# A change to a kernel

A Trainium2 kernel in raw Bass. Each change is traced through the code before it is run; then its result is given, and at the end why.

## The inputs

From the reference program:

~~~python
kernel_name = 'mk_macaron_d1_jaxref_r4_1d248c'
_drawn_inputs = setup_inputs
def setup_inputs(seed: int=0):
    np.random.seed(seed)
    _w = jnp.asarray
    def _L0_attn_setup():
        import jax, jax.numpy as jnp
        import numpy as np
        import math
        B, S, D = (4, 512, 256)
        H = 16
        HD = D // H
        DL = 64
        LAMBDA_DECAY = 0.01
        key = jax.random.key(seed)
        ks = jax.random.split(key, 8)
        sc = lambda fan_in: 1.0 / math.sqrt(fan_in)
        return {'x': jax.random.normal(ks[0], (B, S, D), dtype=jnp.float32), 'W_q': jax.random.normal(ks[1], (D, D), dtype=jnp.float32) * sc(D), 'W_k': jax.random.normal(ks[2], (D, D), dtype=jnp.float32) * sc(D), 'W_v': jax.random.normal(ks[3], (D, D), dtype=jnp.float32) * sc(D), 'W_o': jax.random.normal(ks[4], (D, D), dtype=jnp.float32) * sc(D), 'W_down_kv': jax.random.normal(ks[5], (D, DL), dtype=jnp.float32) * sc(D), 'W_up_k': jax.random.normal(ks[6], (DL, D), dtype=jnp.float32) * sc(DL), 'W_up_v': jax.random.normal(ks[7], (DL, D), dtype=jnp.float32) * sc(DL)}
    _L0_attn_in = _L0_attn_setup()
    def _L0_ffn_setup():
        import jax, jax.numpy as jnp
        import numpy as np
        EMBED = 256
        NUM_EXPERTS = 8
        TOP_K = 2
        key = jax.random.key(seed)
        ks = jax.random.split(key, 6)
        scale = EMBED ** (-0.5)
        return {'x': jax.random.normal(ks[0], (4, 1024, EMBED), jnp.float32), 'router_w': jax.random.normal(ks[1], (EMBED, NUM_EXPERTS), jnp.float32) * scale, 'router_b': jnp.zeros((NUM_EXPERTS,), jnp.float32), 'we_gate': jax.random.normal(ks[2], (NUM_EXPERTS, EMBED, EMBED), jnp.float32) * scale, 'we_up': jax.random.normal(ks[3], (NUM_EXPERTS, EMBED, EMBED), jnp.float32) * scale, 'we_down': jax.random.normal(ks[4], (NUM_EXPERTS, EMBED, EMBED), jnp.float32) * scale}
    _L0_ffn_in = _L0_ffn_setup()
    _d = {'L0_attn_x': _L0_attn_in['x'], 'L0_attn_W_q': _L0_attn_in['W_q'], 'L0_attn_W_k': _L0_attn_in['W_k'], 'L0_attn_W_v': _L0_attn_in['W_v'], 'L0_attn_W_o': _L0_attn_in['W_o'], 'L0_attn_W_down_kv': _L0_attn_in['W_down_kv'], 'L0_attn_W_up_k': _L0_attn_in['W_up_k'], 'L0_attn_W_up_v': _L0_attn_in['W_up_v'], 'L0_ffn_router_w': _L0_ffn_in['router_w'], 'L0_ffn_router_b': _L0_ffn_in['router_b'], 'L0_ffn_we_gate': _L0_ffn_in['we_gate'], 'L0_ffn_we_up': _L0_ffn_in['we_up'], 'L0_ffn_we_down': _L0_ffn_in['we_down']}
    _x0 = _d['L0_attn_x']
    _d['L0_attn_x'] = jax.random.normal(jax.random.fold_in(jax.random.key(seed), 1), (16, 1024, 256), dtype=_x0.dtype)
    del _x0
    return _d
def setup_inputs(seed=0):
    import zlib
    import numpy as np
    out = dict(_drawn_inputs(seed))
    spreads = {'L0_ffn_router_b': (0.0, 0.1)}
    factors = {}
    for name, (base, spread) in spreads.items():
        noise = np.random.default_rng([zlib.crc32(name.encode()), seed]).standard_normal(out[name].shape)
        drawn = base * np.exp(spread * noise) if base else spread * noise
        out[name] = jnp.asarray(drawn.astype(out[name].dtype))
    for name, factor in factors.items():
        out[name] = (out[name] * factor).astype(out[name].dtype)
    return out
~~~

## The kernel

This version passes the check below. Parts that the changes do not touch are left out, as marked.

~~~python
import concourse.bass as bass
from concourse import mybir
from contextlib import ExitStack
import numpy as np
F32 = mybir.dt.float32
BF16 = mybir.dt.bfloat16
F32R = mybir.dt.float32r
I32 = mybir.dt.int32
U32 = mybir.dt.uint32
ACT = mybir.ActivationFunctionType
ALU = mybir.AluOpType
AX = mybir.AxisListType
D = 256
S = 1024
H = 16
HD = 16
DL = 64
E = 8
LAM = 0.01
EPS = 1e-5
NS = 10
FAR = (float(np.exp(LAM * S / 4)), float(np.exp(-LAM * S / 4)))
NP = 12
NR = 3
class Queue:
    def __init__(self, sem):
        self.sem, self.n, self.items, self.seen, self.hold = sem, 0, [], {}, []
    def do(self, f, *after, mark=True):
        waits = []
        after, self.hold = [*self.hold, *after], []
        for tok in after:
            if tok is None:
                continue
            s, v, key = tok
            if self.seen.get(key, 0) < v:
                self.seen[key] = v
                waits.append((s, v))
        tok = None
        if mark:
            self.n += 1
            tok = (self.sem, self.n, id(self.sem))
        self.items.append((waits, f, (self.sem, 1) if mark else None))
        return tok
    def dma(self, stream, out, in_, *after):
        self.do(lambda e: e.dma_start(out, in_), *after, mark=False)
        waits, f, _ = self.items[-1]
        self.items[-1] = (waits, f, (stream.sem, 16))
        return stream.count()
    def last(self):
        return (self.sem, self.n, id(self.sem)) if self.n else None
    def run(self, eng):
        for waits, f, inc in self.items:
            for s, v in waits:
                eng.wait_ge(s, v)
            ins = f(eng)
            if inc:
                ins.then_inc(*inc)
class Stream:
    def __init__(self, sem):
        self.sem, self.n = sem, 0
    def count(self):
        self.n += 16
        return self.last()
    def last(self):
        return (self.sem, self.n, id(self.sem)) if self.n else None
class Core:
    def __init__(self, nc, ctx):
        self.nc, self.ctx, self.streams = nc, ctx, []
        self.pe, self.dve, self.act, self.pool, self.sp = (
            Queue(self.sem(n)) for n in ("s_pe", "s_dve", "s_act", "s_pool", "s_sp"))
        ps = ctx.enter_context(nc.psum_tensor("psum", [128, 4096], F32))
        self.bank = [ps[:, 512 * i:512 * i + 512] for i in range(8)]
        self.A = self.bank[0:4]
        self.T = self.bank[4:7]
        self.V = self.bank[7]
        self.a_n = 0
        self.a_free = [None] * len(self.A)
    def sem(self, name):
        return self.ctx.enter_context(self.nc.semaphore(name))
    def stream(self, name):
        self.streams.append(Stream(self.sem(name)))
        return self.streams[-1]
    def unit(self, fill, use):
        self.empty(*self.filled(fill), use)
    def filled(self, fill):
        i = self.a_n % len(self.A)
        self.a_n += 1
        return i, fill(self.A[i], self.a_free[i])
    def empty(self, i, tok, use):
        self.a_free[i] = use(self.A[i], tok)
    def meet(self):
        at = [q.last() for q in (self.pe, self.dve, self.act, self.pool, self.sp)]
        at += [s.last() for s in self.streams]
        for q in (self.pe, self.dve, self.act, self.pool, self.sp):
            q.hold = at
    def mm(self, out, lhsT, rhs, *after, start=True, stop=True, mark=True):
        return self.pe.do(lambda e: e.matmul(out, lhsT, rhs, start=start, stop=stop), *after, mark=mark)
    def tr(self, out, in_, ident, *after, mark=True):
        return self.pe.do(lambda e: e.transpose(out, in_, ident), *after, mark=mark)
CAP = 16512
CB = CAP // 128
NBLK = 264
HALVES = ((0, 0), (0, 1), (1, 0)) * 2
class Ring:
    def __init__(self, banks):
        self.banks, self.n, self.free = banks, 0, [None] * len(banks)
    def take(self):
        i = self.n % len(self.banks)
        self.n += 1
        return i, self.banks[i], self.free[i]
def moe(c, NT, xin, out, xs, ys, cst, w, begin, tag, tables=None):
    nc, pe, dve, act, pool, sp = c.nc, c.pe, c.dve, c.act, c.pool, c.sp
    ctx = ExitStack()
    def sb(name, shape, dt=F32):
        return ctx.enter_context(nc.sbuf_tensor(tag + name, shape, dt))
    wgu = [sb(f"wgu{i}", [128, 2, E * 512], F32R) for i in range(2)]
    wdn = [sb(f"wdn{i}", [128, 2, E * D], F32R) for i in range(2)]
    wst = sb("wst", [128, 2, 2, D])
    rw = sb("rw", [128, 2, E])
    rb = sb("rb", [128, E])
    ident = sb("ident", [128, 128])
    tri = sb("tri", [128, 128], BF16)
    ones = sb("ones", [128, 128], BF16)
    trif = sb("trif", [128, 128])
    misc = sb("misc", [128, 8 + 8 + 1])
    iota8, ecap, iotap = misc[:, 0:8], misc[:, 8:16], misc[:, 16:17]
    jf = sb("jf", [1, NBLK])
    zero = sb("zero", [128, D])
    P = sb("P", [128, NT, 2])
    EX = sb("EX", [128, NT, 2])
    M = sb("M", [128, NT, 2])
    XB, Z = 8, 4
    X = sb("X", [128, XB, 4, D])
# ... lines 134 to 140 left out
    m8 = sb("m8", [128, Z, 4, 8])
    i8 = sb("i8", [128, Z, 4, 8], U32)
    OH = sb("OH", [128, Z, 4, 2, E])
    O = sb("O", [128, Z, 4, E], BF16)
    base = sb("base", [128, 2, E])
    rk = sb("rk", [128, Z, 4, E])
    pr = sb("pr", [128, Z, 4, 2, E])
    idx = sb("idx", [128, XB, 4, 2], U32)
    s_w, s_pad = (c.stream(tag + n) for n in ("w", "pad"))
    s_ld = [c.stream(f"{tag}ld{i}") for i in range(XB)]
    s_sc = [c.stream(f"{tag}sc{i}") for i in range(XB)]
    def dv(f, *after):
        return dve.do(f, *after)
    ldc = None
    for dst, src in ((ident[:], cst["ident"]), (trif[:], cst["tri"]), (misc[:], cst["misc"]), (jf[:], cst["jf"]),
                     (rw[:], w["rw"].rearrange("(k p) n -> p k n", p=128)),
                     (rb[:], w["rb"].rearrange("(o n) -> o n", o=1).to_broadcast([128, E]))):
        ldc = sp.dma(s_w, dst, src, *begin)
    k1 = dv(lambda e: e.tensor_copy(tri[:], trif[:]), ldc)
    k2 = dv(lambda e: e.memset(ones[:], 1.0))
    k3 = dv(lambda e: e.memset(zero[:], 0.0))
    bt = dv(lambda e: e.tensor_copy(base[:, 0, :], ecap), ldc)
    setup = bt
    xv = xin.rearrange("(g t p) d -> g p t d", p=128, t=4)
    ov = None if tables else out.rearrange("(g t p) d -> g p t d", p=128, t=4)
    NG = NT // 4
    ring = Ring(c.bank)
    okd = {}
    scat = {}
    loads = {}
    def load(g):
        loads[g] = sp.dma(s_ld[g % XB], X[:, g % XB], xv[g], scat.get(g - XB))
    for g in range(min(XB, NG)):
        load(g)
    tb = {}
    bts = [bt]
    def route(g):
        z, xb = g % Z, g % XB
        zb = g % 2
        pz = tb.get(g - Z)
        for t in range(4):
            a = dv(lambda e, t=t, z=z, xb=xb: e.bn_stats(st[:, z, t, :], X[:, xb, t, :]), loads[g], pz)
        for t in range(4):
            a2 = dv(lambda e, t=t, z=z: e.bn_aggr(mv[:, z, t, :], st[:, z, t, :]), a)
        a = dv(lambda e, z=z: e.tensor_scalar_add(ve[:, z, :], mv[:, z, :, 1], EPS), a2)
        yield
        q = act.do(lambda e, z=z: e.activation(sq[:, z, :], ve[:, z, :], ACT.Sqrt), a, pz)
        yield
        a = dv(lambda e, z=z: e.reciprocal(rs[:, z, :], sq[:, z, :]), q)
        a = dv(lambda e, z=z: e.tensor_tensor(sq[:, z, :], rs[:, z, :], rs[:, z, :], ALU.mult), a)
        a = dv(lambda e, z=z: e.tensor_tensor(sq[:, z, :], sq[:, z, :], ve[:, z, :], ALU.mult), a)
        a = dv(lambda e, z=z: e.tensor_scalar(sq[:, z, :], sq[:, z, :], -0.5, 1.5, ALU.mult, ALU.add), a)
        a = dv(lambda e, z=z: e.tensor_tensor(rs[:, z, :], rs[:, z, :], sq[:, z, :], ALU.mult), a)
        for t in range(4):
# ... lines 195 to 210 left out
        okd[g] = tok
        yield
        a = ring.free[i] = dv(lambda e, z=z, bank=bank: e.tensor_tensor(
            lg[:, z], bank[:, 0:32].rearrange("p (t e) -> p t e", t=4),
            rb[:].rearrange("p (o e) -> p o e", o=1).to_broadcast([128, 4, E]), ALU.add), tok)
        for t in range(4):
            b1 = dv(lambda e, t=t, z=z: e.max(m8[:, z, t, :], lg[:, z, t, :]), a)
        for t in range(4):
            b2 = dv(lambda e, t=t, z=z: e.max_index(i8[:, z, t, :], m8[:, z, t, :], lg[:, z, t, :]), b1)
        dv(lambda e, z=z, g=g: e.tensor_copy(M[:, 4 * g:4 * g + 4, :], m8[:, z, :, 0:2]), b1)
        b3 = dv(lambda e, z=z, g=g: e.tensor_copy(EX[:, 4 * g:4 * g + 4, :], i8[:, z, :, 0:2]), b2)
        b4 = dv(lambda e, z=z, g=g: e.tensor_tensor(
            OH[:, z], EX[:, 4 * g:4 * g + 4, :].rearrange("p t (k o) -> p t k o", o=1).to_broadcast([128, 4, 2, E]),
            iota8.rearrange("p (a b e) -> p a b e", a=1, b=1).to_broadcast([128, 4, 2, E]), ALU.is_equal), b3)
        b5 = dv(lambda e, z=z: e.tensor_tensor(O[:, z], OH[:, z, :, 0, :], OH[:, z, :, 1, :], ALU.add), b4, tb.get(("pe", g - Z)))
        yield
        i, bank, free = ring.take()
        r4 = bank[:, 0:32].rearrange("p (t e) -> p t e", t=4)
        c.mm(r4, tri[:], O[:, z], b5, free, k1, k2, start=True, stop=False)
        for t in range(3):
            c.mm(r4[:, t + 1:4, :], ones[:], O[:, z, t:t + 1, :].to_broadcast([128, 3 - t, E]), start=False, stop=(t == 2))
        for t in range(4):
            tok = c.mm(bank[:, 32:40], ones[:], O[:, z, t, :], start=(t == 0), stop=(t == 3))
        tb[("pe", g)] = tok
        yield
        b6 = dv(lambda e, z=z, zb=zb, r4=r4: e.tensor_tensor(
            rk[:, z], r4, base[:, zb].rearrange("p (o e) -> p o e", o=1).to_broadcast([128, 4, E]), ALU.add), tok, bts[0])
        bts[0] = ring.free[i] = dv(lambda e, zb=zb, bank=bank: e.tensor_tensor(base[:, 1 - zb], base[:, zb], bank[:, 32:40], ALU.add),
                               b6)
        b7 = dv(lambda e, z=z: e.tensor_tensor(
            pr[:, z], OH[:, z], rk[:, z].rearrange("p t (o e) -> p t o e", o=1).to_broadcast([128, 4, 2, E]), ALU.mult), b6)
        b8 = dv(lambda e, z=z, g=g: e.tensor_reduce(P[:, 4 * g:4 * g + 4, :], pr[:, z], op=ALU.add, axis=AX.X), b7)
        b9 = dv(lambda e, g=g, xb=xb: e.tensor_copy(idx[:, xb], P[:, 4 * g:4 * g + 4, :]), b8, scat.get(g - XB))
        tb[g] = b9
        for t in range(4):
            for k in range(2):
                pool.do(lambda e, t=t, k=k, xb=xb: e.indirect_dma_start(
                    xs, bass.IndirectOffsetOnAxis(ap=idx[:, xb, t, k:k + 1], axis=0), X[:, xb, t, :], None),
                    b9, k3, *(begin if g == 0 else ()), mark=False)
                wts, f, _ = pool.items[-1]
                pool.items[-1] = (wts, f, (s_sc[xb].sem, 16))
                scat[g] = s_sc[xb].count()
    s_ws = [c.stream(f"{tag}ws{i}") for i in range(2)]
    wfree = [None, None]
    wl = None
    def high(i, ld, dst):
        return act.do(lambda e: e.activation(dst[0], wst[:, i], ACT.Copy), ld)
    def low(i, hi, dst):
        lo = dv(lambda e: e.tensor_tensor(dst[1], wst[:, i], dst[0].bitcast(F32), ALU.subtract), hi)
        wfree[i] = lo
        return lo
# ... lines 262 to 266 left out
    def weights():
        def fetch(i):
            return sp.dma(s_ws[i % 2], wst[:, i % 2], shares[i][0].rearrange("(k p) n -> p k n", p=128), wfree[i % 2], *begin)
        nxt = fetch(0)
        for i, (_s, dst) in enumerate(shares):
            ld, nxt = nxt, None
            if wlow:
                wlow.pop()()
            if i + 1 < len(shares):
                nxt = fetch(i + 1)
            hi = high(i % 2, ld, dst)
            wlow.append(lambda i=i, hi=hi, dst=dst: low(i % 2, hi, dst))
            yield
        wlow.pop()()
    wgen = weights()
    live = {}
    for g in range(NG + 4):
        while len(loads) < NG and len(loads) - XB in scat:
            load(len(loads))
        if g < NG:
            live[g] = route(g)
        for back, steps in ((4, 1), (2, 2), (3, 2), (1, 1), (0, 2)):
            if 0 <= g - back < NG:
                for _s in range(steps):
                    next(live[g - back], None)
        next(wgen, None)
    for _s in wgen:
        pass
    wl = dve.last()
    bt = bts[0]
    zf = NG % 2
    cnt = sb("cnt", [128, E])
    nbi = sb("nbi", [128, E], I32)
    nb = sb("nb", [128, E])
    bend = sb("bend", [128, E])
    ysh = sb("ysh", [128, E])
    dl = sb("dl", [128, E])
    tot = sb("tot", [128, 1])
    padf = sb("padf", [128, E])
    padi = sb("padi", [128, E], U32)
    jt = sb("jt", [1, 4, NBLK])
    tabE = sb("tabE", [1, NBLK], I32)
    tabR = sb("tabR", [1, NBLK], I32)
    G = sb("G", [128, NT, 2])
    T1 = sb("T1", [128, NT, 2])
    yi = sb("yi", [128, NT, 2], U32)
    a = dv(lambda e: e.tensor_scalar(padf[:], base[:, zf], iotap, None, ALU.add), bt)
    padr = dv(lambda e: e.tensor_copy(padi[:], padf[:]), a)
    for x in range(E):
        pool.do(lambda e, x=x: e.indirect_dma_start(
            xs, bass.IndirectOffsetOnAxis(ap=padi[:, x:x + 1], axis=0), zero[:], None), padr, mark=False)
        wts, f, _ = pool.items[-1]
        pool.items[-1] = (wts, f, (s_pad.sem, 16))
        pads = s_pad.count()
    scattered = [s.last() for s in s_sc] + [pads]
    a = dv(lambda e: e.tensor_tensor(cnt[:], base[:, zf], ecap, ALU.subtract), bt)
    a = dv(lambda e: e.tensor_scalar_add(cnt[:], cnt[:], 127.0), a)
    a = dv(lambda e: e.tensor_copy(nbi[:], cnt[:]), a)
    a = dv(lambda e: e.tensor_single_scalar(nbi[:], nbi[:], 7, ALU.arith_shift_right), a)
    a = dv(lambda e: e.tensor_copy(nb[:], nbi[:]), a)
    a = dv(lambda e: e.tensor_copy(bend[:, 0:1], nb[:, 0:1]), a)
    for x in range(1, E):
        a = dv(lambda e, x=x: e.tensor_tensor(bend[:, x:x + 1], bend[:, x - 1:x], nb[:, x:x + 1], ALU.add), a)
    dv(lambda e: e.tensor_scalar_add(tot[:], bend[:, E - 1:E], -1.0), a)
    a = dv(lambda e: e.tensor_tensor(ysh[:], bend[:], nb[:], ALU.subtract), a)
    a = dv(lambda e: e.tensor_scalar_mul(ysh[:], ysh[:], 128.0), a)
    a = dv(lambda e: e.tensor_tensor(ysh[:], ysh[:], ecap, ALU.subtract), a)
    a = dv(lambda e: e.tensor_scalar(dl[:], nb[:], -1.0, float(CB), ALU.mult, ALU.add), a)
    a = dv(lambda e: e.tensor_scalar(jt[:, 0], jf[:], tot[0:1, :], None, ALU.min), a)
    dv(lambda e: e.tensor_copy(jt[:, 2], jt[:, 0]), a)
    a = dv(lambda e: e.memset(jt[:, 1], 0.0))
    for x in range(E - 1):
        a = dv(lambda e, x=x: e.tensor_scalar(jt[:, 3], jt[:, 0], bend[0:1, x:x + 1], None, ALU.is_ge), a)
        dv(lambda e: e.tensor_tensor(jt[:, 1], jt[:, 1], jt[:, 3], ALU.add), a)
        a = dv(lambda e, x=x: e.scalar_tensor_tensor(jt[:, 2], jt[:, 3], dl[0:1, x:x + 1], jt[:, 2], ALU.mult, ALU.add), a)
        a = dve.last()
    dv(lambda e: e.tensor_scalar_mul(jt[:, 3], jt[:, 2], 1.0), a)
    a = dve.last()
    dv(lambda e: e.tensor_copy(tabE[:], jt[:, 1]), a)
    tabs = dv(lambda e: e.tensor_copy(tabR[:], jt[:, 3]), a)
    after = {}
    def results():
        a = tabs
        for x in range(E):
            a = dv(lambda e, x=x: e.tensor_scalar(T1[:], EX[:], float(x), ysh[:, x:x + 1], ALU.is_equal, ALU.mult), a, dve.last())
            a = dv(lambda e: e.tensor_tensor(P[:], P[:], T1[:], ALU.add), a)
        rows = dv(lambda e: e.tensor_copy(yi[:], P[:]), a)
        a = dv(lambda e: e.tensor_tensor(G[:, :, 1], M[:, :, 1], M[:, :, 0], ALU.subtract), a)
        a = act.do(lambda e: e.activation(G[:, :, 1], G[:, :, 1], ACT.Exp), a)
        a = dv(lambda e: e.tensor_scalar(T1[:, :, 0], G[:, :, 1], 2.0, 2.0, ALU.mult, ALU.add), a, rows)
        a = dv(lambda e: e.reciprocal(G[:, :, 0], T1[:, :, 0]), a)
        gates = dv(lambda e: e.tensor_tensor(G[:, :, 1], G[:, :, 1], G[:, :, 0], ALU.mult), a)
        after["rows"], after["gates"] = rows, gates
        if tables:
            sp.dma(s_w, tables[0], yi[:], rows)
            sp.dma(s_w, tables[1], G[:], gates)
    NX, NYB = 8, 6
    xb_ = X[:].rearrange("p a b d -> p (a b) d")
    xg, yb, sg, hb = xb_[:, 0:NX], xb_[:, NX:NX + NYB], xb_[:, 14:16], xb_[:, 16:18]
    xgT = sb("xgT", [128, 3, 2, 256], F32R)
    hT = sb("hT", [128, 2, 2, 256], F32R)
    s_xg = [c.stream(f"{tag}xg{i}") for i in range(NX)]
    s_yo = [c.stream(f"{tag}yo{i}") for i in range(NYB)]
    bk = c.bank
    tx = Ring([bk[0], bk[1]])
# ... lines 372 to 377 left out
    dwn = {}
    ydone = {}
    pe_regs = {}
    quiet = [tabs, act.last(), pe.last(), *scattered]
    def xload(j):
        def f(e):
            r = e.value_load(tabR[0:1, j:j + 1], min_val=0, max_val=8 * CB - 1)
            return e.dma_start(xg[:, j % NX], xs[bass.ds(r * 128, 128), :])
        sp.do(f, tabs, *quiet, n_tr.get(j - NX), mark=False)
        wts, f, _ = sp.items[-1]
        sp.items[-1] = (wts, f, (s_xg[j % NX].sem, 16))
        xl[j] = s_xg[j % NX].count()
    def trx(j):
        i, bank, free = tx.take()
        for k in range(2):
            tok = c.tr(bank[:, 128 * k:128 * k + 128], xg[:, j % NX, 128 * k:128 * k + 128], ident[:], xl[j], free, *quiet)
        n_tr[j] = tok
        hi = act.do(lambda e: e.activation(xgT[:, j % 3, 0], bank[:, 0:256], ACT.Copy), tok, gud.get(j - 3))
        tx.free[i] = xtd[j] = dv(lambda e: e.tensor_tensor(
            xgT[:, j % 3, 1], bank[:, 0:256], xgT[:, j % 3, 0].bitcast(F32), ALU.subtract), hi, gud.get(j - 3))
    def gate_up(j):
        def f(e):
            r = e.value_load(tabE[0:1, j:j + 1], min_val=0, max_val=E - 1)
            rE[j] = r
            return None
        pe.do(f, tabs, mark=False)
        i, bank, free = gu.take()
        for k, (p, q) in enumerate(HALVES):
            tok = pe.do(lambda e, k=k, p=p, q=q, bank=bank: e.matmul(
                bank, xgT[:, j % 3, p, 128 * (k // 3):128 * (k // 3) + 128], wgu[q][:, k // 3, bass.ds(rE[j] * 512, 512)],
                start=(k == 0), stop=(k == 5)), xtd[j], free, wl)
        gud[j] = tok
        a = act.do(lambda e: e.activation(sg[:, j % 2], bank[:, 0:256], ACT.Silu), tok, hd.get(j - 2), quiet[2])
        hd[j] = gu.free[i] = dv(lambda e: e.tensor_tensor(hb[:, j % 2], sg[:, j % 2], bank[:, 256:512], ALU.mult), a,
                                trh.get(j - 2))
    def trh_(j):
        i, bank, free = th.take()
        for k in range(2):
            tok = c.tr(bank[:, 128 * k:128 * k + 128], hb[:, j % 2, 128 * k:128 * k + 128], ident[:], hd[j], free)
        trh[j] = tok
        hi = dv(lambda e: e.tensor_copy(hT[:, j % 2, 0], bank[:, 0:256]), tok, dwn.get(j - 2))
        th.free[i] = htd[j] = dv(lambda e: e.tensor_tensor(
            hT[:, j % 2, 1], bank[:, 0:256], hT[:, j % 2, 0].bitcast(F32), ALU.subtract), hi)
    def down(j):
        i, bank, free = yk.take()
        for k, (p, q) in enumerate(HALVES):
            tok = pe.do(lambda e, k=k, p=p, q=q, bank=bank: e.matmul(
                bank[:, 0:D], hT[:, j % 2, p, 128 * (k // 3):128 * (k // 3) + 128], wdn[q][:, k // 3, bass.ds(rE[j] * D, D)],
                start=(k == 0), stop=(k == 5)), htd[j], free)
        dwn[j] = tok
        eng = act
        cp = lambda e: e.activation(yb[:, j % NYB], bank[:, 0:D], ACT.Copy)
        a = yk.free[i] = eng.do(cp, tok, s_yo[j % NYB].last())
        ydone[j] = sp.dma(s_yo[j % NYB], ys[128 * j:128 * j + 128, :], yb[:, j % NYB], a)
    NB = min(NBLK, 2 * NT + 8)
    for j in range(min(NX, NB)):
        xload(j)
    trx(0)
    trx(1)
    for j in range(NB + 2):
        if j < NB:
            gate_up(j)
        if j == 4:
            results()
        if 1 <= j < NB + 1:
            trh_(j - 1)
        if j + 2 < NB:
            trx(j + 2)
        if j >= 2:
            down(j - 2)
        if j + NX < NB:
            xload(j + NX)
    if tables:
        ctx.close()
        return [s.last() for s in (s_w, *s_yo)]
    yall = [s.last() for s in s_yo]
    quiet = [dve.last(), act.last(), pe.last()]
    CBF = 3
    Xc = X[:, 0:CBF]
    Y = sb("Y", [128, CBF, 8, D])
    s_cl = [c.stream(f"{tag}cl{i}") for i in range(CBF)]
    s_cg = [c.stream(f"{tag}cg{i}") for i in range(CBF)]
    s_co = [c.stream(f"{tag}co{i}") for i in range(CBF)]
    last = {}
    for g in range(NG):
        z = g % CBF
        ld = sp.dma(s_cl[z], Xc[:, z], xv[g], *quiet, *yall, s_co[z].last())
        for t in range(4):
            for k in range(2):
                pool.do(lambda e, t=t, k=k, g=g, z=z: e.indirect_dma_start(
                    Y[:, z, 2 * t + k, :], None, ys[0:128 * NB, :],
                    bass.IndirectOffsetOnAxis(ap=yi[:, 4 * g + t, k:k + 1], axis=0)), *yall, after["rows"], last.get(g - CBF), mark=False)
                wts, f, _ = pool.items[-1]
                pool.items[-1] = (wts, f, (s_cg[z].sem, 16))
                got = s_cg[z].count()
        for t in range(4):
            a = dv(lambda e, t=t, z=z, g=g: e.scalar_tensor_tensor(
                Xc[:, z, t], Y[:, z, 2 * t], G[:, 4 * g + t, 0:1], Xc[:, z, t], ALU.mult, ALU.add), ld, got, after["gates"])
        for t in range(4):
            a2 = dv(lambda e, t=t, z=z, g=g: e.scalar_tensor_tensor(
                Xc[:, z, t], Y[:, z, 2 * t + 1], G[:, 4 * g + t, 1:2], Xc[:, z, t], ALU.mult, ALU.add), a)
        last[g] = a2
        sp.dma(s_co[z], ov[g], Xc[:, z], a2)
    ctx.close()
    return [s.last() for s in s_co]
def attention(c, B, x0, ys, tables, x1, x2, parts, mdram, cst, w):
    nc, pe, dve, act, pool, sp = c.nc, c.pe, c.dve, c.act, c.pool, c.sp
    ctx = ExitStack()
    def sb(name, shape, dt=F32):
        return ctx.enter_context(nc.sbuf_tensor("at_" + name, shape, dt))
    qst = sb("qst", [99, NS, 2, S], BF16)
    kst = sb("kst", [99, NS, 2, S], BF16)
    P = sb("P", [128, NP, 512])
    NSD = 40
    Sd = sb("Sd", [128, NSD, 128])
    V = sb("V", [128, 2, 8, H, 17])
    XR = sb("XR", [128, 8, D])
# ... lines 495 to 498 left out
    OT = sb("OT", [128, 8, D])
    OF = sb("OF", [128, 2, 512])
# ... lines 501 to 533 left out
    def fold(a):
        return a.rearrange("(k p) n -> p k n", p=128)
# ... lines 536 to 547 left out
        def fill(bank, free, i=i):
            for j in range(2):
                t = c.tr(bank[:, 128 * j:128 * j + 128], wk[:, i, 128 * j:128 * j + 128], ident[:],
                         wsum, loaded, free)
            return t
        def use(bank, tok, i=i):
            fT[i] = dve.do(lambda e: e.tensor_copy(
                Ou[:, 0].rearrange("p (j i q) -> p j i q", j=2, i=2)[:, :, i, :],
                bank[:, 0:256].rearrange("p (j q) -> p j q", j=2)), tok, wsum)
            return fT[i]
        c.unit(fill, use)
    def fill_wkv(bank, free):
        for i in range(2):
            for j in range(2):
                t = c.mm(bank[:, i * DL:(i + 1) * DL], Ou[:, 0, 256 * j + 128 * i:256 * j + 128 * i + 128],
                         wd[:, j, :], fT[0], fT[1], free, start=(j == 0), stop=(j == 1))
        return t
    def use_wkv(bank, tok):
        return dve.do(lambda e: e.tensor_copy(wkv[:], bank[:, 0:128].rearrange("p (k n) -> p k n", k=2)), tok)
    c.unit(fill_wkv, use_wkv)
    setup = dve.last()
# ... lines 569 to 572 left out
    xl = {}
    def xload(b, *after):
        sp.dma(s_x, XR[:], x0[b].rearrange("(t p) d -> p t d", p=128), *after)
        sp.dma(s_x, yib[:], tables[0][:, 8 * b:8 * b + 8, :], added.get(b - 1))
        xl[b] = sp.dma(s_x, gab[:], tables[1][:, 8 * b:8 * b + 8, :], added.get(b - 1))
        return xl[b]
    added, x1s = {}, {}
    rows = xT[:].rearrange("p k (t d) -> p (k t) d", d=D)
    def combine(b):
        ld = xload(b) if b == 0 else xl[b]
        for half in range(2):
            for t in range(4):
                for k in range(2):
                    pool.do(lambda e, t=t, k=k, half=half: e.indirect_dma_start(
                        rows[:, 2 * t + k, :], None, ys,
                        bass.IndirectOffsetOnAxis(ap=yib[:, 4 * half + t, k:k + 1], axis=0)),
                        ld, prepd.get(b - 1), added.get(b), mark=False)
                    wts, f, _ = pool.items[-1]
                    pool.items[-1] = (wts, f, (s_y.sem, 16))
                    got = s_y.count()
            for _s in range(20):
                yield
            a = None
            for k in range(2):
                for t in range(4):
                    tt = 4 * half + t
                    a = dve.do(lambda e, t=t, tt=tt, k=k: e.scalar_tensor_tensor(
                        XR[:, tt, :], rows[:, 2 * t + k, :], gab[:, tt, k:k + 1], XR[:, tt, :], ALU.mult, ALU.add),
                        got, ld, dve.last() if k and not t else None)
                    if t == 3:
                        yield
            added[b] = a
        x1s[b] = sp.dma(s_x1, x1[b].rearrange("(t p) d -> p t d", p=128), XR[:], added[b])
        for _s in range(3):
            yield
# ... lines 608 to 616 left out
        a2 = act.do(lambda e: e.activation(sq[:], ve[:], ACT.Sqrt), a)
# ... lines 618 to 633 left out
                def fill(bank, free, ch=ch, k=k):
                    for t in range(4):
                        tok = c.tr(bank[:, 128 * t:128 * t + 128], XR[:, 4 * ch + t, 128 * k:128 * k + 128],
                                   ident[:], xn, free)
                    return tok
                def use(bank, tok, ch=ch, k=k):
                    xTd[ch] = act.do(lambda e: e.activation(xT[:, k, 512 * ch:512 * ch + 512], bank[:], ACT.Copy),
                                     tok, added[b], prepd.get(b - 1))
                    return xTd[ch]
# ... lines 643 to 647 left out
            def fill(bank, free, ch=ch):
                for k in range(2):
                    tok = c.mm(bank[0:DL, :], wkv[:, k, :], xT[:, k, 512 * ch:512 * ch + 512], xTd[ch], setup, free,
                               start=(k == 0), stop=(k == 1))
                return tok
            def use(bank, tok, ch=ch):
                latd[ch] = act.do(lambda e: e.activation(lat[:, 512 * ch:512 * ch + 512], bank[0:DL, :], ACT.Copy), tok)
                return latd[ch]
# ... lines 656 to 669 left out
                    def use(bank, tok):
                        prev = st_pool.get("q")
                        for v in range(2):
                            st_pool["f"] = act.do(lambda e, v=v, far=far: e.activation(
                                qf[:, v], bank[:], ACT.Copy, scale=far[v]), tok, prev)
                        return st_pool["f"]
# ... lines 676 to 700 left out
            def fill(bank, free):
                for j in range(2):
                    t = 2 * t2 + j
                    tok = c.mm(bank[:, 256 * j:256 * j + 256], lat[:, 128 * t:128 * t + 128], wuv[:], latd[t // 4], free)
                return tok
            def use(bank, tok):
                vdone[b] = act.do(lambda e, t2=t2, b=b: e.activation(
                    V[:, b % 2, 2 * t2:2 * t2 + 2, :, 0:16],
                    bank[:].rearrange("p (t h d) -> p t h d", t=2, h=H), ACT.Copy), tok, vread.get(b - 2))
                return vdone[b]
# ... lines 711 to 718 left out
    NH = B * H
# ... lines 720 to 797 left out
        def turn():
            def fill(bank, free):
                mt = c.tr(bank[0:8, 0:128], m[:, z, :], ident[:], mdone[n], free)
                mreadpe[n] = mt
                return mt
            def use(bank, tok):
                t0[0] = dve.do(lambda e: e.tensor_scalar_mul(mT[:, y], bank[0:8, 0:128], -1.0), tok)
                return t0[0]
            c.unit(fill, use)
        def split():
            t1 = dve.do(lambda e: e.tensor_copy(mp[:, y, 0, :], mT[:, y]), t0[0], wrote.get(n - 2))
            t2 = dve.do(lambda e: e.tensor_tensor(mT[:, y], mT[:, y], mp[:, y, 0, :], ALU.subtract), t1)
            t3 = dve.do(lambda e: e.tensor_copy(mp[:, y, 1, :], mT[:, y]), t2)
            t0[1] = dve.do(lambda e: e.tensor_tensor(mp[:, y, 2, :], mT[:, y], mp[:, y, 1, :], ALU.subtract), t3)
        def send():
            wrote[n] = sp.dma(s_m[y], mdram[z], mp[:, y], t0[1], mrow.get(n - 4))
            for v in range(2):
                mrow[n] = sp.dma(s_mr[s], qst[96:99, s, v, :].rearrange("c (t q) -> c t q", q=128),
                                 mdram[z].rearrange("t c q -> c t q"), wrote[n], free_of(n))
        return [turn, split, send]
    def free_of(n):
        return tdone[(n - NS) // 4] if n >= NS else None
# ... lines 820 to 875 left out
    def normed(g, qh, ev):
        b = g // 4
        def fill(bank, free):
            for t in range(4):
                tok = c.tr(bank[:, 128 * t:128 * t + 128], Ou[:, qh, 128 * t:128 * t + 128], ident[:], ev, free)
            wfold[("o", qh)] = tok
            oread.add((g + 1, qh))
            return tok
# ... lines 884 to 897 left out
        resl = {}
        def resload(tt):
            r = tt % NR
            resl[tt] = sp.dma(s_res[r], res[:, r, :], x1[b, 128 * tt:128 * tt + 128, :], x1s[b], s_yr[r].last())
        for tt in range(NR):
# ... lines 903 to 905 left out
                def fill(bank, free):
                    for t in range(4):
                        tok = c.tr(bank[:, 128 * t:128 * t + 128], OT[:, 4 * ch + t, 128 * k:128 * k + 128],
                                   ident[:], otd, free)
                    wfold["otr"] = tok
                    return tok
                def use(bank, tok):
                    wfold["of"] = act.do(lambda e, k=k: e.activation(OF[:, k, :], bank[:], ACT.Copy), tok, wfold.get("pj"))
                    return wfold["of"]
# ... lines 915 to 920 left out
                def fill(bank, free):
                    for k in range(2):
                        tok = c.mm(bank[:, 0:D], OF[:, k, 128 * t:128 * t + 128], wo[:, k, :], wfold["of"], free,
                                   start=(k == 0), stop=(k == 1))
                    wfold["pj"] = tok
                    return tok
                def use(bank, tok):
                    rr = dve.do(lambda e, r=r: e.tensor_tensor(res[:, r, :], bank[:, 0:D], res[:, r, :], ALU.add), tok, ld)
                    sp.dma(s_yr[r], x2[b, 128 * tt:128 * tt + 128, :], res[:, r, :], rr)
                    return rr
# ... lines 931 to 937 left out
        for _ in work:
# ... lines 939 to 946 left out
    LEAD = 8
    ahead = [(f(b), 64 * (4 * b - back) + at) for b in range(1, B) for f, back, at in ((combine, 6, 0), (prep, 5, -8))]
    def advance():
        if next(ahead[0][0], 1) == 1:
            ahead.pop(0)
    while sdone[0] < min(2 * (32 + LEAD), 16 * NH):
        next(ss)
        if ahead:
            advance()
    step = 0
    for g in t_stream():
        if step % 64 in (4, 16, 28, 44) and g and nf < NH:
            while nf // H not in pdone:
                advance()
            fill_stack(nf)
            nf += 1
        due = len(ahead) and step >= ahead[0][1]
        next(ss, None)
        if due and step % 8 not in (1, 3, 5):
            advance()
        elif late_work and (step % 4 == 1 or not due) and next(late_work[0], 1) == 1:
            late_work.pop(0)
        step += 1
    for _ in ss:
        pass
    for w_ in late_work:
        for _ in w_:
            pass
    ctx.close()
    return [s.last() for s in s_yr]
def consts():
    t = np.arange(S, dtype=np.float64) - (S / 4 - 0.5)
    i = np.arange(128, dtype=np.float64)
    e = np.arange(E, dtype=np.float32)
    misc = np.concatenate([np.tile(e, (128, 1)), np.tile(e * CAP, (128, 1)), i[:, None]], 1).astype(np.float32)
    return {
        "tri": (i[:, None] < i[None, :]).astype(np.float32),
        "misc": misc,
        "jf": np.arange(NBLK, dtype=np.float32)[None, :],
        "ident": np.eye(128, dtype=np.float32),
        "decn": np.tile(np.exp(-LAM * t[:512]).astype(np.float32), (128, 1)),
        "decp": np.tile(np.exp(LAM * t[:512]).astype(np.float32), (128, 1)),
        "dm": np.exp(np.minimum(0.0, 2 * LAM * (i[:, None] - i[None, :]))).astype(np.float32),
    }
_INS = ['L0_attn_x', 'L0_attn_W_q', 'L0_attn_W_k', 'L0_attn_W_v', 'L0_attn_W_o', 'L0_attn_W_down_kv', 'L0_attn_W_up_k',
        'L0_attn_W_up_v', 'L0_ffn_router_w', 'L0_ffn_router_b', 'L0_ffn_we_gate', 'L0_ffn_we_up', 'L0_ffn_we_down']
_ROUTE = ("ident", "tri", "misc", "jf")
def program(nc, a, cst, out):
    B = 16
    x, wq, wk, wv, wo, wdn, wuk, wuv, rw, rb, eg, eu, ed = a
    with ExitStack() as ctx:
        c = Core(nc, ctx)
        x1 = nc.dram_tensor("x1", [B, S, D], F32).ap()
        x2 = nc.dram_tensor("x2", [B, S, D], F32).ap()
        xs = nc.dram_tensor("xs", [E * CAP, D], F32).ap()
        ys = nc.dram_tensor("ys", [NBLK * 128, D], F32).ap()
        parts = nc.dram_tensor("parts", [2, 2, H, 3, HD, 2, S], BF16).ap()
        mdram = nc.dram_tensor("mdram", [4, 8, 3, 128], BF16).ap()
        tables = [nc.dram_tensor(f"table{i}", [128, B * S // 128, 2], dt).ap() for i, dt in enumerate((U32, F32))]
        we = {"rw": rw, "rb": rb, "g": eg, "u": eu, "d": ed}
        wa = {"q": wq, "k": wk, "v": wv, "o": wo, "down": wdn, "upk": wuk, "upv": wuv}
        def flat(t):
            return t.rearrange("b s d -> (b s) d")
        moe(c, B * S // 128, flat(x), None, xs, ys, cst, we, [], "m1", tables)
        c.meet()
        attention(c, B, x, ys, tables, x1, x2, parts, mdram, cst, wa)
        c.meet()
        moe(c, B * S // 128, flat(x2), flat(out), xs, ys, cst, we, [], "m2")
        ends = [s.last() for s in c.streams if s.n]
        block = ctx.enter_context(nc.Block())
        @block.sync
        def _(e):
            c.sp.run(e)
            for sem, n, _k in ends:
                e.wait_ge(sem, n)
        @block.scalar
        def _(e):
            c.act.run(e)
        @block.vector
        def _(e):
            c.dve.run(e)
        @block.tensor
        def _(e):
            c.pe.run(e)
        @block.gpsimd
        def _(e):
            c.pool.run(e)
def kernel(**inputs):
    import concourse.bacc as _bacc
    from concourse.bass_utils import run_bass_kernel_spmd as _run
    nc = _bacc.Bacc("TRN2", target_bir_lowering=False, num_devices=1)
    arrays, args = {}, []
    for name in _INS:
        v = np.ascontiguousarray(inputs[name])
        arrays[f"in_{name}"] = v
        args.append(nc.dram_tensor(f"in_{name}", v.shape, mybir.dt.from_np(v.dtype), kind="ExternalInput").ap())
    cst = {}
    for name, v in consts().items():
        arrays[f"const_{name}"] = v
        cst[name] = nc.dram_tensor(f"const_{name}", v.shape, F32, kind="ExternalInput").ap()
    out = nc.dram_tensor("out", (16, S, D), F32, kind="ExternalOutput").ap()
# ... lines 1048 to 1051 left out
~~~

## The check

Each version is built for the chip and then run in the instruction-level simulator with its race detector on. The run must end, and the outputs must be finite and agree with the reference within bounds. A version can fail by a data race, a semaphore race, a deadlock, NaN or inf, wrong values, a read of memory that it has not written, or a refusal by the build. The simulator fills memory that was never written with NaN and refuses most reads of bytes that still belong to an earlier tile.

## Change 1, to the kernel above

~~~diff
--- before.py
+++ after.py
@@ -97,9 +97,8 @@
         return self.pe.do(lambda e: e.matmul(out, lhsT, rhs, start=start, stop=stop), *after, mark=mark)
     def tr(self, out, in_, ident, *after, mark=True):
         return self.pe.do(lambda e: e.transpose(out, in_, ident), *after, mark=mark)
-CAP = 16512
-CB = CAP // 128
-NBLK = 264
+NBLK = 272
+XROWS = 16 * (8192 + 128)
 HALVES = ((0, 0), (0, 1), (1, 0)) * 2
 class Ring:
     def __init__(self, banks):
@@ -108,9 +107,12 @@
         i = self.n % len(self.banks)
         self.n += 1
         return i, self.banks[i], self.free[i]
-def moe(c, NT, xin, out, xs, ys, cst, w, begin, tag, tables=None):
+def moe(c, NT, xin, out, xs, ys, cst, w, begin, tag, tables=None, H=1):
     nc, pe, dve, act, pool, sp = c.nc, c.pe, c.dve, c.act, c.pool, c.sp
     ctx = ExitStack()
+    CB = NT // H + 1
+    CAP = 128 * CB
+    NR_ = H * E
     def sb(name, shape, dt=F32):
         return ctx.enter_context(nc.sbuf_tensor(tag + name, shape, dt))
     wgu = [sb(f"wgu{i}", [128, 2, E * 512], F32R) for i in range(2)]
@@ -122,8 +124,10 @@
     tri = sb("tri", [128, 128], BF16)
     ones = sb("ones", [128, 128], BF16)
     trif = sb("trif", [128, 128])
-    misc = sb("misc", [128, 8 + 8 + 1])
-    iota8, ecap, iotap = misc[:, 0:8], misc[:, 8:16], misc[:, 16:17]
+    misc = sb("misc", [128, 17])
+    iota8, region, iotap = misc[:, 0:8], misc[:, 0:NR_], misc[:, 16:17]
+    first = sb("first", [128, NR_])
+    fin = sb("fin", [128, NR_])
     jf = sb("jf", [1, NBLK])
     zero = sb("zero", [128, D])
     P = sb("P", [128, NT, 2])
@@ -159,8 +163,8 @@
     k1 = dv(lambda e: e.tensor_copy(tri[:], trif[:]), ldc)
     k2 = dv(lambda e: e.memset(ones[:], 1.0))
     k3 = dv(lambda e: e.memset(zero[:], 0.0))
-    bt = dv(lambda e: e.tensor_copy(base[:, 0, :], ecap), ldc)
-    setup = bt
+    fs = dv(lambda e: e.tensor_scalar_mul(first[:], region, float(CAP)), ldc)
+    bt = dv(lambda e: e.tensor_copy(base[:, 0, :], first[:, 0:E]), fs)
     xv = xin.rearrange("(g t p) d -> g p t d", p=128, t=4)
     ov = None if tables else out.rearrange("(g t p) d -> g p t d", p=128, t=4)
     NG = NT // 4
@@ -237,6 +241,11 @@
             rk[:, z], r4, base[:, zb].rearrange("p (o e) -> p o e", o=1).to_broadcast([128, 4, E]), ALU.add), tok, bts[0])
         bts[0] = ring.free[i] = dv(lambda e, zb=zb, bank=bank: e.tensor_tensor(base[:, 1 - zb], base[:, zb], bank[:, 32:40], ALU.add),
                                b6)
+        if (g + 1) % (NG // H) == 0:
+            part = (g + 1) // (NG // H)
+            bts[0] = dv(lambda e: e.tensor_copy(fin[:, E * part - E:E * part], base[:, 1 - zb]), bts[0])
+            if part < H:
+                bts[0] = dv(lambda e: e.tensor_copy(base[:, 1 - zb], first[:, E * part:E * part + E]), bts[0])
         b7 = dv(lambda e, z=z: e.tensor_tensor(
             pr[:, z], OH[:, z], rk[:, z].rearrange("p t (o e) -> p t o e", o=1).to_broadcast([128, 4, 2, E]), ALU.mult), b6)
         b8 = dv(lambda e, z=z, g=g: e.tensor_reduce(P[:, 4 * g:4 * g + 4, :], pr[:, z], op=ALU.add, axis=AX.X), b7)
@@ -289,55 +298,59 @@
             if 0 <= g - back < NG:
                 for _s in range(steps):
                     next(live[g - back], None)
-        next(wgen, None)
+        if g >= 5:
+            next(wgen, None)
     for _s in wgen:
         pass
     wl = dve.last()
     bt = bts[0]
-    zf = NG % 2
-    cnt = sb("cnt", [128, E])
-    nbi = sb("nbi", [128, E], I32)
-    nb = sb("nb", [128, E])
-    bend = sb("bend", [128, E])
-    ysh = sb("ysh", [128, E])
-    dl = sb("dl", [128, E])
+    cnt = sb("cnt", [128, NR_])
+    nbi = sb("nbi", [128, NR_], I32)
+    nb = sb("nb", [128, NR_])
+    bend = sb("bend", [128, NR_])
+    ysh = sb("ysh", [128, NR_])
+    dl = sb("dl", [128, NR_])
     tot = sb("tot", [128, 1])
-    padf = sb("padf", [128, E])
-    padi = sb("padi", [128, E], U32)
+    padf = sb("padf", [128, NR_])
+    padi = sb("padi", [128, NR_], U32)
     jt = sb("jt", [1, 4, NBLK])
     tabE = sb("tabE", [1, NBLK], I32)
     tabR = sb("tabR", [1, NBLK], I32)
     G = sb("G", [128, NT, 2])
     T1 = sb("T1", [128, NT, 2])
     yi = sb("yi", [128, NT, 2], U32)
-    a = dv(lambda e: e.tensor_scalar(padf[:], base[:, zf], iotap, None, ALU.add), bt)
+    a = dv(lambda e: e.tensor_scalar(padf[:], fin[:], iotap, None, ALU.add), bt)
     padr = dv(lambda e: e.tensor_copy(padi[:], padf[:]), a)
-    for x in range(E):
-        pool.do(lambda e, x=x: e.indirect_dma_start(
-            xs, bass.IndirectOffsetOnAxis(ap=padi[:, x:x + 1], axis=0), zero[:], None), padr, mark=False)
-        wts, f, _ = pool.items[-1]
-        pool.items[-1] = (wts, f, (s_pad.sem, 16))
+    for x in range(NR_):
+        def pad(e, x=x):
+            r = e.value_load(padi[0:1, x:x + 1], min_val=0, max_val=NR_ * CAP - 128)
+            return e.dma_start(xs[bass.ds(r, 128), :], zero[:])
+        sp.do(pad, padr, k3, mark=False)
+        wts, f, _ = sp.items[-1]
+        sp.items[-1] = (wts, f, (s_pad.sem, 16))
         pads = s_pad.count()
     scattered = [s.last() for s in s_sc] + [pads]
-    a = dv(lambda e: e.tensor_tensor(cnt[:], base[:, zf], ecap, ALU.subtract), bt)
+    a = dv(lambda e: e.tensor_tensor(cnt[:], fin[:], first[:], ALU.subtract), bt)
     a = dv(lambda e: e.tensor_scalar_add(cnt[:], cnt[:], 127.0), a)
     a = dv(lambda e: e.tensor_copy(nbi[:], cnt[:]), a)
     a = dv(lambda e: e.tensor_single_scalar(nbi[:], nbi[:], 7, ALU.arith_shift_right), a)
     a = dv(lambda e: e.tensor_copy(nb[:], nbi[:]), a)
     a = dv(lambda e: e.tensor_copy(bend[:, 0:1], nb[:, 0:1]), a)
-    for x in range(1, E):
+    for x in range(1, NR_):
         a = dv(lambda e, x=x: e.tensor_tensor(bend[:, x:x + 1], bend[:, x - 1:x], nb[:, x:x + 1], ALU.add), a)
-    dv(lambda e: e.tensor_scalar_add(tot[:], bend[:, E - 1:E], -1.0), a)
+    dv(lambda e: e.tensor_scalar_add(tot[:], bend[:, NR_ - 1:NR_], -1.0), a)
     a = dv(lambda e: e.tensor_tensor(ysh[:], bend[:], nb[:], ALU.subtract), a)
     a = dv(lambda e: e.tensor_scalar_mul(ysh[:], ysh[:], 128.0), a)
-    a = dv(lambda e: e.tensor_tensor(ysh[:], ysh[:], ecap, ALU.subtract), a)
+    a = dv(lambda e: e.tensor_tensor(ysh[:], ysh[:], first[:], ALU.subtract), a)
     a = dv(lambda e: e.tensor_scalar(dl[:], nb[:], -1.0, float(CB), ALU.mult, ALU.add), a)
     a = dv(lambda e: e.tensor_scalar(jt[:, 0], jf[:], tot[0:1, :], None, ALU.min), a)
     dv(lambda e: e.tensor_copy(jt[:, 2], jt[:, 0]), a)
     a = dv(lambda e: e.memset(jt[:, 1], 0.0))
-    for x in range(E - 1):
+    for x in range(NR_ - 1):
         a = dv(lambda e, x=x: e.tensor_scalar(jt[:, 3], jt[:, 0], bend[0:1, x:x + 1], None, ALU.is_ge), a)
         dv(lambda e: e.tensor_tensor(jt[:, 1], jt[:, 1], jt[:, 3], ALU.add), a)
+        if x % E == E - 1:
+            dv(lambda e: e.scalar_tensor_tensor(jt[:, 1], jt[:, 3], -float(E), jt[:, 1], ALU.mult, ALU.add), dve.last())
         a = dv(lambda e, x=x: e.scalar_tensor_tensor(jt[:, 2], jt[:, 3], dl[0:1, x:x + 1], jt[:, 2], ALU.mult, ALU.add), a)
         a = dve.last()
     dv(lambda e: e.tensor_scalar_mul(jt[:, 3], jt[:, 2], 1.0), a)
@@ -348,7 +361,11 @@
     def results():
         a = tabs
         for x in range(E):
-            a = dv(lambda e, x=x: e.tensor_scalar(T1[:], EX[:], float(x), ysh[:, x:x + 1], ALU.is_equal, ALU.mult), a, dve.last())
+            for p in range(H):
+                tt = slice(p * NT // H, (p + 1) * NT // H)
+                last_ = dv(lambda e, x=x, tt=tt, r=E * p + x: e.tensor_scalar(
+                    T1[:, tt], EX[:, tt], float(x), ysh[:, r:r + 1], ALU.is_equal, ALU.mult), a, dve.last())
+            a = last_
             a = dv(lambda e: e.tensor_tensor(P[:], P[:], T1[:], ALU.add), a)
         rows = dv(lambda e: e.tensor_copy(yi[:], P[:]), a)
         a = dv(lambda e: e.tensor_tensor(G[:, :, 1], M[:, :, 1], M[:, :, 0], ALU.subtract), a)
@@ -381,7 +398,7 @@
     quiet = [tabs, act.last(), pe.last(), *scattered]
     def xload(j):
         def f(e):
-            r = e.value_load(tabR[0:1, j:j + 1], min_val=0, max_val=8 * CB - 1)
+            r = e.value_load(tabR[0:1, j:j + 1], min_val=0, max_val=NR_ * CB - 1)
             return e.dma_start(xg[:, j % NX], xs[bass.ds(r * 128, 128), :])
         sp.do(f, tabs, *quiet, n_tr.get(j - NX), mark=False)
         wts, f, _ = sp.items[-1]
@@ -429,7 +446,54 @@
         cp = lambda e: e.activation(yb[:, j % NYB], bank[:, 0:D], ACT.Copy)
         a = yk.free[i] = eng.do(cp, tok, s_yo[j % NYB].last())
         ydone[j] = sp.dma(s_yo[j % NYB], ys[128 * j:128 * j + 128, :], yb[:, j % NYB], a)
-    NB = min(NBLK, 2 * NT + 8)
+    NB = 2 * NT + NR_
+    CBF = 3
+    if not tables:
+        Xc = xb_[:, 20:32].rearrange("p (a b) d -> p a b d", b=4)
+        Y = sb("Y", [128, CBF, 8, D])
+        s_cl = [c.stream(f"{tag}cl{i}") for i in range(CBF)]
+        s_cg = [c.stream(f"{tag}cg{i}") for i in range(CBF)]
+        s_co = [c.stream(f"{tag}co{i}") for i in range(CBF)]
+    added = {}
+    def fetch(g, *after_):
+        z = g % CBF
+        ld = sp.dma(s_cl[z], Xc[:, z], xv[g], *quiet, s_co[z].last())
+        for t in range(4):
+            for k in range(2):
+                pool.do(lambda e, t=t, k=k, g=g, z=z: e.indirect_dma_start(
+                    Y[:, z, 2 * t + k, :], None, ys[0:128 * (NB // H * (g // (NG // H) + 1)), :],
+                    bass.IndirectOffsetOnAxis(ap=yi[:, 4 * g + t, k:k + 1], axis=0)), *after_, after["rows"],
+                    added.get(g - CBF), mark=False)
+                wts, f, _ = pool.items[-1]
+                pool.items[-1] = (wts, f, (s_cg[z].sem, 16))
+                got = s_cg[z].count()
+        return ld, got
+    def add(g, ld, got):
+        z = g % CBF
+        for t in range(4):
+            a = dv(lambda e, t=t, z=z, g=g: e.scalar_tensor_tensor(
+                Xc[:, z, t], Y[:, z, 2 * t], G[:, 4 * g + t, 0:1], Xc[:, z, t], ALU.mult, ALU.add), ld, got, after["gates"])
+        for t in range(4):
+            a2 = dv(lambda e, t=t, z=z, g=g: e.scalar_tensor_tensor(
+                Xc[:, z, t], Y[:, z, 2 * t + 1], G[:, 4 * g + t, 1:2], Xc[:, z, t], ALU.mult, ALU.add), a)
+        added[g] = a2
+    def combine(groups, *after_):
+        got = {}
+        for g in [*groups, None, None]:
+            if g is not None:
+                got[g] = fetch(g, *after_)
+            yield
+            n = len(got)
+            if g is not None and g - 1 in got:
+                add(g - 1, *got[g - 1])
+            if g is None and groups[-1] not in added:
+                add(groups[-1], *got[groups[-1]])
+            for q in groups:
+                if q in added and q not in stored and (q + 1 in added or g is None):
+                    stored.add(q)
+                    sp.dma(s_co[q % CBF], ov[q], Xc[:, q % CBF], added[q])
+    stored = set()
+    early = iter(())
     for j in range(min(NX, NB)):
         xload(j)
     trx(0)
@@ -447,37 +511,18 @@
             down(j - 2)
         if j + NX < NB:
             xload(j + NX)
+        if H > 1 and j == NB // H + 4:
+            early = combine(range(NG // H), *[s.last() for s in s_yo])
+        if j % 7 == 0:
+            next(early, None)
     if tables:
         ctx.close()
         return [s.last() for s in (s_w, *s_yo)]
+    for _s in early:
+        pass
     yall = [s.last() for s in s_yo]
-    quiet = [dve.last(), act.last(), pe.last()]
-    CBF = 3
-    Xc = X[:, 0:CBF]
-    Y = sb("Y", [128, CBF, 8, D])
-    s_cl = [c.stream(f"{tag}cl{i}") for i in range(CBF)]
-    s_cg = [c.stream(f"{tag}cg{i}") for i in range(CBF)]
-    s_co = [c.stream(f"{tag}co{i}") for i in range(CBF)]
-    last = {}
-    for g in range(NG):
-        z = g % CBF
-        ld = sp.dma(s_cl[z], Xc[:, z], xv[g], *quiet, *yall, s_co[z].last())
-        for t in range(4):
-            for k in range(2):
-                pool.do(lambda e, t=t, k=k, g=g, z=z: e.indirect_dma_start(
-                    Y[:, z, 2 * t + k, :], None, ys[0:128 * NB, :],
-                    bass.IndirectOffsetOnAxis(ap=yi[:, 4 * g + t, k:k + 1], axis=0)), *yall, after["rows"], last.get(g - CBF), mark=False)
-                wts, f, _ = pool.items[-1]
-                pool.items[-1] = (wts, f, (s_cg[z].sem, 16))
-                got = s_cg[z].count()
-        for t in range(4):
-            a = dv(lambda e, t=t, z=z, g=g: e.scalar_tensor_tensor(
-                Xc[:, z, t], Y[:, z, 2 * t], G[:, 4 * g + t, 0:1], Xc[:, z, t], ALU.mult, ALU.add), ld, got, after["gates"])
-        for t in range(4):
-            a2 = dv(lambda e, t=t, z=z, g=g: e.scalar_tensor_tensor(
-                Xc[:, z, t], Y[:, z, 2 * t + 1], G[:, 4 * g + t, 1:2], Xc[:, z, t], ALU.mult, ALU.add), a)
-        last[g] = a2
-        sp.dma(s_co[z], ov[g], Xc[:, z], a2)
+    for _s in combine(range(NG - NG // H, NG), *yall):
+        pass
     ctx.close()
     return [s.last() for s in s_co]
 def attention(c, B, x0, ys, tables, x1, x2, parts, mdram, cst, w):
@@ -977,11 +1022,9 @@
 def consts():
     t = np.arange(S, dtype=np.float64) - (S / 4 - 0.5)
     i = np.arange(128, dtype=np.float64)
-    e = np.arange(E, dtype=np.float32)
-    misc = np.concatenate([np.tile(e, (128, 1)), np.tile(e * CAP, (128, 1)), i[:, None]], 1).astype(np.float32)
     return {
         "tri": (i[:, None] < i[None, :]).astype(np.float32),
-        "misc": misc,
+        "misc": np.concatenate([np.tile(np.arange(16), (128, 1)), i[:, None]], 1).astype(np.float32),
         "jf": np.arange(NBLK, dtype=np.float32)[None, :],
         "ident": np.eye(128, dtype=np.float32),
         "decn": np.tile(np.exp(-LAM * t[:512]).astype(np.float32), (128, 1)),
@@ -998,7 +1041,7 @@
         c = Core(nc, ctx)
         x1 = nc.dram_tensor("x1", [B, S, D], F32).ap()
         x2 = nc.dram_tensor("x2", [B, S, D], F32).ap()
-        xs = nc.dram_tensor("xs", [E * CAP, D], F32).ap()
+        xs = nc.dram_tensor("xs", [XROWS, D], F32).ap()
         ys = nc.dram_tensor("ys", [NBLK * 128, D], F32).ap()
         parts = nc.dram_tensor("parts", [2, 2, H, 3, HD, 2, S], BF16).ap()
         mdram = nc.dram_tensor("mdram", [4, 8, 3, 128], BF16).ap()
@@ -1009,9 +1052,9 @@
             return t.rearrange("b s d -> (b s) d")
         moe(c, B * S // 128, flat(x), None, xs, ys, cst, we, [], "m1", tables)
         c.meet()
-        attention(c, B, x, ys, tables, x1, x2, parts, mdram, cst, wa)
+        attention(c, B, x, ys[0:128 * 264, :], tables, x1, x2, parts, mdram, cst, wa)
         c.meet()
-        moe(c, B * S // 128, flat(x2), flat(out), xs, ys, cst, we, [], "m2")
+        moe(c, B * S // 128, flat(x2), flat(out), xs, ys, cst, we, [], "m2", H=2)
         ends = [s.last() for s in c.streams if s.n]
         block = ctx.enter_context(nc.Block())
         @block.sync
~~~

### Trace

1. Hunks in order.
- Constants: `CAP`, `CB` leave module scope; `NBLK` 264→272; `XROWS` = 133120.
- `moe` gains `H=1`, local `CB`, `CAP`, `NR_`.
- `misc` holds 0..15 plus the partition index; `first`, `fin` are new.
- `first` is region times `CAP`; `base` slot 0 starts from it; `setup` goes.
- `route` snapshots `fin` and restarts `base` at a half boundary.
- `next(wgen)` starts at g = 5.
- Count tables widen to `NR_`; pad writes move from Pool indirect DMA to SP plain DMA with a register offset.
- The block table wraps the expert number at x = 7; `results` works per half.
- `xload` bound, `NB`, `Xc`, `Y` and streams `cl`, `cg`, `co` change; the final combine becomes a generator, run partly early.
- `xs` becomes `XROWS` rows; attention receives `ys[0:128 * 264, :]`; m2 uses `H=2`.

2. Sizes. NT = 128 and NG = 32. For m1, CB = 129, CAP = 16512, NR_ = 8, and 8·16512 = 132096 rows fit in 133120. For m2, CB = 65, CAP = 8320, NR_ = 16, using exactly 133120 rows. NB is 264 and 272, both within `NBLK`. All offsets stay below 2^24, so fp32 holds them exactly. The parameter `H` shadows the global 16 only inside `moe`; attention still has 16.

3. First bytes of `first`: `fs` waits `ldc`, the count of 96 after all six loads, so `misc` has landed. `bt` waits `fs`. Columns 0..7 still serve `iota8`, column 16 serves `iotap`. The const array has 16+1 columns, matching `misc`. No printed line in `moe` uses `setup`; part of `route` is left out and is not guessed at.

4. Does the half boundary disturb ranks? At g = 15, zb = 1: b6 reads `base[:, 1]`, the add writes `base[:, 0]`, the new copy puts it in `fin[:, 0:8]` waiting `bts[0]`, then `base[:, 0]` receives `first[:, 8:16]`. At g = 16, zb = 0, b6 reads `base[:, 0]` and waits the new `bts[0]`. At g = 31, part = 2 fills `fin[:, 8:16]` and no restart follows. `part` and `zb` are locals of one generator per g, so late binding is harmless. The bank's `ring.free[i]` remains the add, its last reader. For H = 1 the copy occurs at g = 31 with part = 1. `bt = bts[0]` then covers `fin`.

5. Weights delayed. Loop trips 5..35 give 31 steps, and the following `for _s in wgen` drains any rest before `wl = dve.last()`. No token depends on an earlier step.

6. Pad bounds. A token selects an expert at most once, so a half region has at most 8192 rows: largest start is 15·8320 + 8192 = 132992, equal to `NR_ * CAP - 128`, and the last row is 133119. In m1 the largest is 7·16512 + 16384 = 131968 = 132096 − 128. `padi[0:1, x]` has iotap 0, so the 128 rows start at the region's end. The DMA waits `padr` and `k3`, covering the index and `zero`.

7. Are pads ordered against scatters? SP has waited only `scat.get(g-XB)`, up to group 23; scatters for 24..31 can be in flight on the Pool queue. Pads write [fin, fin+128), scatters write rows below `fin` in each region, and neither enters the next region. Actual bytes are disjoint. A checker that took the destination `xs` of an indirect DMA as wholly written would see SP and Pool unordered here; the Trainium skill does not say how such a checker behaves. The real rows never meet. Readers are closed by `quiet`, which includes `*scattered` with `pads`.

8. `s_pad`: eight or sixteen increments of 16, waited only at the full total. A partial sum cannot satisfy that wait, which meets the skill's DMA page on shared semaphores.

9. Block table for m2: 15 trips. At x = 7 `jt3` marks j ≥ bend[7]; seven earlier marks plus this make 8, and −8 returns 0. At x = 14 the result is 7. The added instruction waits `dve.last()`, and only jt[:, 1] changes, while jt[:, 2] accumulates `CB - nb`. Total blocks are at most floor((32768+16·127)/128) = 271, within 272. First-half blocks are at most floor((16384+8·127)/128) = 135, within 136. Operands are SBUF with an immediate, legal for VectorE.

10. `results`: halves use tt 0:64 and 64:128 with ysh columns x and 8+x. Groups 0..15 own tiles 0..63, consistent with step 4. Both halves of `T1` are written before the add: `last_` is later on the same in-order engine count.

11. `Xc` space. `xb_` has 32 rows of 256: xg 0..7, yb 8..13, sg 14..15, hb 16..17, Xc 20..31. There is no overlap. Old readers of those X slots include bn_stats, PE work and scatters; `fetch` waits `*quiet`, which holds tabs, act, pe and scattered. `quiet` is no longer rebound. `Y` keeps its 24 KiB and merely moves earlier; growth elsewhere is small and the left-out allocations prevent a total.

12. Early combine start. At j = 140, `down(138)` has been emitted, so the `s_yo` counts cover blocks 0..138. The view for g < 16 is `ys[0:17408]`, blocks 0..135. Later writes are blocks 139..271, disjoint even as whole views. Each `s_yo` has one DMA in flight since the copy into `yb` waits its last count, so no later increment fills an earlier wait. The arguments are evaluated at creation, before block 139 counts.

13. Slot reuse. At fetch(3), z = 0: is store 0 emitted? Trip g = 2 adds group 1 and stores 0, because 1 is in `added`. At fetch(8), trip 7 added 6 and stored 5, whose slot is 2. So `s_co[z].last()` covers g−3, and `added.get(g - CBF)` frees `Y`. The tail: None adds 15, then stores 14 and 15. Second call: fetch(16), slot 1, group 13 is stored and added; `g - 1 in got` is false for 15. Group 31 is added and stored at the end. `for _s in early` finishes leftovers before the second call.

14. Could queues cycle? SP load g waits store g−3, earlier in SP; that store waits a DVE add; the add waits its Pool gather and load, both issued on an earlier trip. Pool gathers wait SP writes already queued, `rows` from j = 4, and older adds. DVE interleaving introduces only backward waits. The pads precede xload on SP and wait DVE work whose weight loads are already issued.

15. Final combine waits `*yall` after all 272 downs, and reads `ys[0:34816]`. Each `s_cg` group totals 128 for eight gathers; the add waits the whole total. `gates` is waited before `G` is read. m1 writes 264 blocks, exactly the view given to attention. `meet` separates the shared `xs` and `ys` uses.

16. Weighing: printed lines yield consistent indices, bounds and waits. The riskiest new access is the SP pad into `xs` beside in-flight Pool scatters; it is closed by the disjoint rows from `fin` and by `*scattered` for readers. The residual risk is a race report over that pair. Expected result: the version passes.

Verdict before the run: it passes the check (chance of passing: 66 in 100).

### Result

The version passed the check.

## Why change 1 passed

A near version failed with a semaphore race:

~~~text
SemaphoreRace: DVE (I-55455) waits for semaphore $210 m2cg0 >= 16, which can be met by Pool (I-128531) (incremented it to 16) and also by Pool (I-128552) (incremented it to 128): on hardware the wait may pass after either.
~~~

From that version to this one:

~~~diff
--- before.py
+++ after.py
@@ -462,10 +462,11 @@
             for k in range(2):
                 pool.do(lambda e, t=t, k=k, g=g, z=z: e.indirect_dma_start(
-                    Y[:, z, 2 * t + k, :], None, ys[0:128 * NB, :],
+                    Y[:, z, 2 * t + k, :], None, ys[0:128 * (NB // H * (g // (NG // H) + 1)), :],
                     bass.IndirectOffsetOnAxis(ap=yi[:, 4 * g + t, k:k + 1], axis=0)), *after_, after["rows"],
                     added.get(g - CBF), mark=False)
                 wts, f, _ = pool.items[-1]
                 pool.items[-1] = (wts, f, (s_cg[z].sem, 16))
-        return ld, s_cg[z].count()
+                got = s_cg[z].count()
+        return ld, got
     def add(g, ld, got):
         z = g % CBF
@@ -1052,5 +1053,5 @@
         moe(c, B * S // 128, flat(x), None, xs, ys, cst, we, [], "m1", tables)
         c.meet()
-        attention(c, B, x, ys, tables, x1, x2, parts, mdram, cst, wa)
+        attention(c, B, x, ys[0:128 * 264, :], tables, x1, x2, parts, mdram, cst, wa)
         c.meet()
         moe(c, B * S // 128, flat(x2), flat(out), xs, ys, cst, we, [], "m2", H=2)
~~~

The place that could most easily break is the gather count in `fetch`. Eight indirect DMAs fill `Y[:, z]` and each adds 16 to `s_cg[z]`, so a group adds 128. This version calls `got = s_cg[z].count()` inside the `k` loop, once per DMA. The returned token is therefore 128 for the first use of a slot, and `add` waits for all eight gathers.

The near version called `s_cg[z].count()` once, at the `return`. Its token was 16 while the DMAs still raised the semaphore to 128. The message shows exactly this: DVE waits for `m2cg0 >= 16`, which the Pool DMA that made it 16 and the one that made it 128 can both meet. An add could start with seven gathers outstanding.

The deciding rule lies behind the message: a wait must not be satisfiable by an increment that it did not count, unless that increment is ordered after the wait or after the increments that the wait counted. The Trainium skill's DMA page agrees that only the full count shows that data has landed.

Slot reuse holds because the gathers of `g` wait `added.get(g - CBF)`, whose add already waited the full total. The early gathers' rows (within blocks 0 to 135, which the narrower `ys` view spans) are apart from later writes (blocks 139 to 271). No run printed here isolates that view.

On a chip. No chip run of this version is shown, and a pass in the simulator leaves that open.

The trace in hindsight. The forecast was right. Step 15 decided the point the near version's message concerns: eight gathers total 128 and the add waits for all of it. Step 13 supports it by tracing slot reuse through group 31. Step 7 left open whether the pad writes would be reported against Pool scatters in flight; the simulator reported nothing. Steps 3, 5 and 11 touch left-out lines (part of `route`, `shares`, allocations) and say so or leave the total unformed; the passing build settles the space question.

To carry over. When a gather loop moves into a helper that returns a wait token, check that the counter advances once per issued DMA, so the token equals the full sum of increments for that slot.
